# A change to a kernel

A Trainium2 kernel in raw Bass. Each change is traced through the code before it is run; then its result is given, and at the end why.

## The inputs

From the reference program:

~~~python
kernel_name = 'mk_lm_tower_d2_tok_ids256_r4_b534eb'
~~~

The reference program's inputs, by name, type and shape:

~~~text
x: int32 [16, 256]
itok_BS_0_63: int32 [16, 256]
L0_tok_move_table: float32 [250, 128]
L0_tok_pp_table: float32 [256, 32]
L0_tok_W: float32 [64, 160]
L0_tok_b: float32 [64]
L0_attn_Wk1: float32 [64, 64]
L0_attn_bk1: float32 [64]
L0_attn_Wk2: float32 [64, 64]
L0_attn_bk2: float32 [64]
L0_attn_Wq1: float32 [64, 64]
L0_attn_bq1: float32 [64]
L0_attn_Wq2: float32 [64, 64]
L0_attn_bq2: float32 [64]
L0_attn_Wv: float32 [64, 64]
L0_attn_bv: float32 [64]
L0_attn_ln_w: float32 [64]
L0_attn_ln_b: float32 [64]
L0_attn_Wo: float32 [64, 64]
L0_attn_bo: float32 [64]
L0_ffn_Wr: float32 [64, 8]
L0_ffn_br: float32 [8]
L0_ffn_ln_g: float32 [8, 64]
L0_ffn_ln_b: float32 [8, 64]
L0_ffn_W1: float32 [8, 64, 256]
L0_ffn_b1: float32 [8, 256]
L0_ffn_W2: float32 [8, 256, 64]
L0_ffn_b2: float32 [8, 64]
L1_attn_Wq: float32 [4, 64, 64]
L1_attn_Wk: float32 [4, 64, 64]
L1_attn_Wv: float32 [4, 64, 64]
L1_attn_Wo: float32 [4, 64, 64]
L1_attn_bo: float32 [4, 64]
L1_attn_ln1_g: float32 [4, 64]
L1_attn_ln1_b: float32 [4, 64]
L1_attn_W1: float32 [4, 64, 256]
L1_attn_b1: float32 [4, 256]
L1_attn_W2: float32 [4, 256, 64]
L1_attn_b2: float32 [4, 64]
L1_attn_ln2_g: float32 [4, 64]
L1_attn_ln2_b: float32 [4, 64]
L1_ffn_Wg: float32 [8, 64]
L1_ffn_bg: float32 [8]
L1_ffn_W1: float32 [8, 256, 64]
L1_ffn_b1: float32 [8, 256]
L1_ffn_W2: float32 [8, 64, 256]
L1_ffn_b2: float32 [8, 64]
~~~

## The kernel

This version passes the check below. Parts that the changes do not touch are left out, as marked.

~~~python
from contextlib import ExitStack
import concourse.bass as bass
from concourse import mybir
ALU = mybir.AluOpType
ACT = mybir.ActivationFunctionType
F32 = mybir.dt.float32
BF16 = mybir.dt.bfloat16
I32 = mybir.dt.int32
AX_X = mybir.AxisListType.X
P = 128
D = 64
S = 256
B = 16
G = 4
U = 2
GC = 512
# ... lines 17 to 19 left out
HID = 256
LAYERS = 4
DH = 8
EPS = 1e-5
PHASES = 64
MAGIC = 0x5F1FFFF9
NEWTON_A, NEWTON_B = 0.703952253, 2.38924456
# ... lines 27 to 33 stand in the diff
        self.count = [0] * 8
        self.at = {}
    def add(self, key, bank):
        self.at[key] = (bank, self.count[bank])
        self.count[bank] += 1
def plan_psum():
# ... lines 40 to 65 left out
    for g in range(G):
        plan.add(("v0", g), g % 2)
        for h in range(2):
            for jb in range(2):
                plan.add(("score", g, h, jb), 2 + 2 * h + jb)
        if 1 <= g < 3:
            plan.add(("ret", g - 1), 6 + (g - 1) % 2)
    for what, g, b in (("ret", 2, 6), ("xt", 0, 0), ("xt", 1, 7), ("o0", 0, 0), ("o0", 1, 7), ("ret", 3, 1),
                       ("xt", 2, 6), ("xt", 3, 7), ("o0", 2, 0), ("o0", 3, 1)):
        plan.add(("xt", 1, g) if what == "xt" else (what, g), b)
    def prepare(m, u, banks):
# ... lines 77 to 80 left out
        for n, key in enumerate(keys):
            plan.add(key, banks[n % len(banks)])
    def moe(m):
        prepare(m, 0, (5, 6, 7))
        plan.at["before experts", m] = list(plan.count)
# ... lines 86 to 89 left out
    plan.at["before L1"] = list(plan.count)
    moe(1)
    return plan.at
PAIRS = E // 2
STEPS = G * E
class Step:
    def __init__(self, m, u, pair, n):
        self.m, self.n, self.s, self.g = m, n, n // 2, 2 * u + n % 2
        self.ring = n % 2
        self.e = 2 * pair + self.s
        self.t = 2 * PAIRS * 4 * m + PAIRS * 4 * u + 4 * pair + n
        self.first = self.t < 2
        self.very_first = self.t == 0
# ... lines 103 to 111 stand in the diff
    def __init__(self, n):
        self.n, self.done = n, n + 1
        self.g, self.layer = n % G, n // G
        self.ring = n % 2
        self.last = self.layer == LAYERS - 1
def job_at(t, stage):
    return Job(t - stage) if 0 <= t - stage < JOBS else None
def bank_before(t, what, nth=1):
    at = [n for n, (w, _, _, k) in enumerate(BEAT) if w == what and k == nth][0]
    for back in range(1, 4 * len(BEAT)):
        ago, n = divmod(at - back, len(BEAT))
        name, stage, bank, k = BEAT[n]
        m = t + ago - stage
        if bank == BEAT[at][2] and 0 <= m < JOBS:
            return name, PER_JOB[name] * m + k
    return None, 0
class Chain:
    def __init__(self, eng, sem):
        self.eng, self.sem, self.n = eng, sem, 0
    def __call__(self, ins):
        ins.then_inc(self.sem, 1)
        self.n += 1
        return ins
    def settle(self):
        self.eng.wait_ge(self.sem, self.n)
def lm_tower(nc, a, out):
    use = plan_psum()
    ctx = ExitStack()
    with ctx:
        def sb(name, shape, dt=F32):
            return ctx.enter_context(nc.sbuf_tensor(name, shape, dt))
# ... lines 143 to 149 stand in the diff
        Cen = sb("Cen", [P, G * GC])
        Rest = sb("Rest", [P, G * GC])
        XT = sb("XT", [P, G * GC])
        mom = sb("mom", [P, G * E, 3])
        stat = sb("stat", [P, 4, G * E])
        Ph = sb("Ph", [P, G, 4 * GC])
# ... lines 156 to 158 left out
        Gk = sb("Gk", [P, 2, 2, GC])
        ff = Gk[:, :, :, :].rearrange("p a b c -> p (a b c)")[:, 0:LAYERS * (HID + P)].rearrange(
            "p (l c) -> p l c", l=LAYERS)
        Turn = Rest
        Sc = sb("Sc", [P, 2, 4, 384])
        Vt = sb("Vt", [P, G, GC])
        Hd = sb("Hd", [P, 2, 2, 2, GC])
        XE = Ph[:, 3, :]
        Acc = Rest
        w1all = Hd[0:D, :, :, :, :].rearrange("p a b c d -> p (a b c d)")[:, 0:E * HID]
        Tmp = sb("Tmp", [P, GC])
        Wb = sb("Wb", [P, 2, GC])
        Yt = Wb
        Qe = Ph[:, 0, :].rearrange("p (n c) -> p n c", n=G)
# ... lines 173 to 180 stand in the diff
        rt = sb("rt", [P, 8, UT])
        comb = sb("comb", [P, 16, 16])
        combr = sb("combr", [P, 16, 16])
        comb3 = sb("comb3", [P, 16, 3, 16], BF16)
        CT = sb("CT", [P, G * GC], BF16)
        ident = sb("ident", [P, P])
        identb = sb("identb", [P, P], BF16)
# ... lines 188 to 193 stand in the diff
        epos_i = sb("epos_i", [P, UT], I32)
        epos = sb("epos", [P, UT])
        prio_i = sb("prio_i", [P, UT * E], I32)
        prio = sb("prio", [P, UT * E])
        turn = sb("turn", [P, 8])
# ... lines 199 to 201 left out
        ppT = sb("ppT", [32, S])
# ... lines 203 to 214 left out
        rows0 = rows[:, 0:2 * D].rearrange("p (n d) -> p n d", n=2)
        bdg = sb("bdg", [P, 2, 2 * E])
        rowg = rows[:, 2 * D:2 * D + 2 * E].rearrange("p (n e) -> p n e", n=2)
        b2col = sb("b2col", [P, 2, E])
        b1all = sb("b1all", [P, 2, E, 2])
# ... lines 220 to 229 stand in the diff
        psum_full = [sem(f"psum_full{b}") for b in range(8)]
# ... lines 231 to 237 stand in the diff
        l1_means = [sem(f"l1_means{w}") for w in range(2)]
        centred = [sem(f"centred{w}") for w in range(2)]
        normed = [sem(f"normed{w}") for w in range(2)]
        w1m_in = [sem(f"w1m_in{m}") for m in range(2)]
        w2m_in = [sem(f"w2m_in{m}") for m in range(2)]
        out_done = sem("out_done")
        zeros_ready, consts_ready, ident_ready = sem("zeros_ready"), sem("consts_ready"), sem("ident_ready")
        pool_step, dve_step, act_step = sem("pool_step"), sem("dve_step"), sem("act_step")
        iota_ready, b1all_in, select_ready = sem("iota_ready"), sem("b1all_in"), sem("select_ready")
        tables_ready, onehot_ready = sem("tables_ready"), sem("onehot_ready")
        tab_lhs_ready = sem("tab_lhs_ready")
        means_ready, cen_ready, xn_ready = sem("means_ready"), sem("cen_ready"), sem("xn_ready")
        frac_ready, cs_ready, hx_ready = sem("frac_ready"), sem("cs_ready"), sem("hx_ready")
        gap_ready, tanh_ready = sem("gap_ready"), sem("tanh_ready")
        w1_scaled, comb_ready, b1_in = sem("w1_scaled"), sem("comb_ready"), sem("b1_in")
        up_made, up_read = sem("up_made"), sem("up_read")
# ... lines 254 to 259 stand in the diff
            eng.wait_ge(psum_full[b], n + 1)
        def taken(eng, key):
            b, n = use[key]
            eng.wait_ge(psum_free[b], n + 1)
        def bank_free(key):
# ... lines 265 to 267 left out
            return bank[b]
        def made(ins, key):
            ins.then_inc(psum_full[use[key][0]], 1)
        def read(ins, key):
            ins.then_inc(psum_free[use[key][0]], 1)
        def ps(key):
# ... lines 274 to 279 stand in the diff
        def l1_taken(eng, what, job):
            n = PER_JOB[what]
            eng.wait_ge(l1_read[what], n * job.n + n)
        def l1_reused(eng, what, job):
            if job.n >= 2:
                eng.wait_ge(l1_made[what], PER_JOB[what] * (job.n - 1))
# ... lines 286 to 290 left out
        def gslice(g):
            return slice(g * GC, (g + 1) * GC)
        def gsl(t, g):
            return t[:, gslice(g)]
        def usl(t, u):
            return t[:, u * UC:(u + 1) * UC].rearrange("p (t d) -> p t d", d=D)
        def tiles(t, g):
            return gsl(t, g).rearrange("p (t d) -> p t d", d=D)
        def row(ap, n=E):
            return ap.unsqueeze(1).broadcast_to([P, n, D])
        def wide(ap, n, d=D):
            return ap.unsqueeze(2).broadcast_to([P, n, d])
        @block.sync
        def _(sp):
            sp.dma_start(mtT[:, :], a["move_tableT"]).then_inc(tab_in, 16)
            sp.dma_start(tokW[:, :], a["tok_WT"][0:P, :]).then_inc(tab_in, 16)
            sp.dma_start(ppW[:, :], a["tok_WT"][P:P + 32, :]).then_inc(tab_in, 16)
            sp.dma_start(ppT[:, :], a["pp_tableT"]).then_inc(tab_in, 16)
            sp.dma_start(tokb[0:96, :], a["tok_b"].partition_broadcast(96)).then_inc(tab_in, 16)
            for g in range(G):
                sl = slice(g * UC, (g + 1) * UC)
                sp.dma_start(tok_i[:, sl], a["x"][sl].partition_broadcast(P)).then_inc(tok_in[g], 16)
                sp.dma_start(pp_i[0:96, sl], a["itok"][sl].partition_broadcast(96)).then_inc(tok_in[g], 16)
            def expert_weights(m):
                src = a[f"w1e{m}"].rearrange("e p c -> p e c")
                sp.dma_start(w1m[:, :, 0:HID + (m == 0)], src).then_inc(w1m_in[m], 16)
                sp.dma_start(w2m[:, :, :], a[f"w2e{m}"].rearrange("e p c -> p e c")).then_inc(w2m_in[m], 16)
# ... lines 318 to 329 stand in the diff
            for layer in range(LAYERS):
                sp.dma_start(ff[:, layer, HID:HID + P].rearrange("p (c d) -> p c d", c=2),
                             a["l1_W2"][layer].rearrange("(c p) d -> p c d", c=2)).then_inc(l1w_in, 16)
            sp.wait_ge(up_made, 4 * STEPS)
            sp.wait_ge(down_made, STEPS)
            expert_weights(1)
            for g in range(G):
                taken(sp, ("at", 1, g))
                for h in range(2):
                    for jb in range(2):
                        dst = out[4 * g + 2 * h + jb].rearrange("(j p) d -> p j d", p=P)
                        src = gsl(Hs, g).rearrange("p (b j k d) -> p b j k d", b=2, j=2, k=2)[:, jb, :, h, :]
                        sp.dma_start(dst, src).then_inc(out_done, 16)
            sp.wait_ge(out_done, 16 * B)
        @block.gpsimd
        def _(pool):
            step = Chain(pool, pool_step)
            gp = nc.gpsimd
            step(gp.iota(iota_i[:, :], [[0, 1]], base=0, channel_multiplier=1))
            step(gp.iota(epos_i[:, :], [[0, 4], [P, 2], [0, 2]], base=1, channel_multiplier=1))
            step(gp.iota(prio_i[:, :], [[0, UT], [-1, E]], base=E, channel_multiplier=0))
            step.settle()
            step(gp.tensor_copy(epos[:, :], epos_i[:, :]))
            step(gp.tensor_copy(prio[:, :], prio_i[:, :]))
            gp.tensor_copy(iota_f[:, 0:1], iota_i[:, :]).then_inc(iota_ready, 1)
            gp.memset(bd0[:, :, :], 0.0)
            gp.memset(bdg[:, :, :], 0.0)
            gp.memset(w_enc1[:, :, :], 0.0)
            gp.memset(w_enc2[:, :, :], 0.0)
            gp.memset(onescol[:, :], 1.0).then_inc(zeros_ready, 1)
            step(gp.memset(ident[:, :], 0.0))
            step(gp.memset(select[:, :, :], 0.0))
            step(gp.memset(headmask[:, :], 1.0))
            step(gp.memset(causal[:, :], 1.0))
            step.settle()
            gp.affine_select(out=ident[:, :], in_=ident[:, :], compare_op=ALU.not_equal, fill=1.0, base=0,
                             pattern=[[-1, P]], channel_multiplier=1).then_inc(ident_ready, 1)
            hm = headmask[:, :].rearrange("p (b c) -> p b c", c=DH)
            step(gp.affine_select(out=hm, in_=hm, compare_op=ALU.is_ge, fill=0.0, base=0,
                                  pattern=[[-DH, P // DH], [0, DH]], channel_multiplier=1))
            step.settle()
            step(gp.affine_select(out=hm, in_=hm, compare_op=ALU.is_ge, fill=0.0, base=DH - 1,
                                  pattern=[[DH, P // DH], [0, DH]], channel_multiplier=-1))
            for c in (0, 2):
# ... lines 374 to 381 stand in the diff
            gp.tensor_copy(identb[:, :], ident[:, :]).then_inc(consts_ready, 1)
            for part in range(3):
                sel = select[:, :, :].rearrange("p e (h d) -> p e h d", h=2)
                ins = gp.affine_select(out=sel, in_=sel, compare_op=ALU.not_equal, fill=1.0, base=-16 * part,
                                       pattern=[[-1, E], [-E, 2], [0, D]], channel_multiplier=1)
# ... lines 387 to 392 left out
            for u in range(U):
                pool.wait_ge(xn_ready, ln_count(0, u))
                step(gp.tensor_tensor(usl(Hs, u), usl(Hs, u), usl(Xs, u), ALU.add))
                step.settle()
                gp.tensor_tensor(usl(Hs, u), usl(Hs, u), row(rows0[:, 1, :], UT), ALU.add).then_inc(hx_ready, 1)
        @block.scalar
        def _(act):
            ac = nc.scalar
# ... lines 401 to 403 left out
            for h in range(2):
                hs = slice(h * D, (h + 1) * D)
                act.dma_start(w_enc1[hs, h, :], a["enc1"]).then_inc(enc_in, 16)
                act.dma_start(w_enc2[hs, h, :], a["enc2"][h]).then_inc(enc_in, 16)
                act.dma_start(bd0[hs, :, hs], a["Wvo"]).then_inc(enc_in, 16)
                act.dma_start(bdg[hs, :, h * E:(h + 1) * E], a["gates"]).then_inc(enc_in, 16)
# ... lines 410 to 413 left out
            act.dma_start(rows1[:, :, :, :].rearrange("p l w d -> p (l w d)"),
                          a["l1_rows"].partition_broadcast(P)).then_inc(l1_in, 16)
            for h in range(2):
                act.dma_start(b2c[h * D:(h + 1) * D, :],
                              a["l1_rows"].rearrange("(l w d) -> d l w", l=LAYERS, w=2)[:, :, 1]).then_inc(l1_in, 16)
            def xt_out(t, g):
                key = ("xt", t, g)
                full(act, key)
                if t == 0:
                    read(ac.copy(gsl(XT, g), ps(key)[:, :]), key)
                else:
                    read(ac.activation(gsl(XT, g), ps(key)[:, :], ACT.Identity, scale=v_ln0[:, 0:1],
                                       bias=v_ln0[:, 1:2]), key)
            def embed_out(g):
                full(act, ("embed", g))
                read(ac.copy(gsl(XT, g), ps(("embed", g))[:, :]), ("embed", g))
            embed_out(0)
            for g in range(G):
# ... lines 432 to 434 left out
                read(ac.copy(gsl(Hs, g), ps(("rows", g))[:, :]), ("rows", g))
                act.wait_ge(w1m_in[0], 16)
                for e in (2 * g, 2 * g + 1):
                    ac.activation(w1m[:, e, 0:HID], w1m[:, e, 0:HID], ACT.Copy,
                                  scale=w1m[:, e, HID:HID + 1]).then_inc(w1_scaled, 1)
            def gelus(u):
                for g in (2 * u, 2 * u + 1):
                    for h in range(2):
# ... lines 443 to 445 left out
                        read(ac.activation(Gk[:, g % 2, h, :], ps(("enc1", g, h))[:, :], ACT.Gelu,
                                           bias=v_b1[:, 0:1]), ("enc1", g, h))
            def tanhs(g):
                for kind in range(2):
                    for h in range(2):
# ... lines 451 to 453 left out
                        read(ac.activation(Ph[:, g, n * GC:(n + 1) * GC], ps(key)[:, :], ACT.Tanh,
# ... lines 455 to 460 left out
            xt_out(0, 2)
            xt_out(0, 3)
            tanhs(1)
            gelus(1)
# ... lines 465 to 475 stand in the diff
            for g in range(G):
                act.wait_ge(frac_ready, g + 1)
                ac.activation(Ph[:, g, :], Ph[:, g, :], ACT.Sin, scale=TWO_PI).then_inc(cs_ready, 1)
                if g >= 2:
# ... lines 480 to 486 left out
            def turned_out(m, g):
                key = ("xm", m, g)
                full(act, key)
                read(ac.copy(gsl(XT, g), ps(key)[:, :]), key)
            def tanh_gap(m, u):
                act.wait_ge(gap_ready, 2 * m + u + 1)
                ac.activation(rt[:, 6 + u, :], rt[:, 4 + u, :], ACT.Tanh, scale=0.5).then_inc(tanh_ready, 1)
            def operand_out(g):
                key = ("xe", 0, g)
                full(act, key)
                read(ac.copy(gsl(XE, g), ps(key)[:, :]), key)
            def weights_out(m, u):
                key = ("ct", m, u)
                full(act, key)
                read(ac.copy(CT[0:48, u * UC:(u + 1) * UC], ps(key)[0:48, :].bitcast(BF16)), key)
# ... lines 502 to 508 left out
            def experts(m):
                func = ACT.Gelu if m == 0 else ACT.Relu
                def hidden(st):
                    for k in range(4):
                        act.wait_ge(up_made, 4 * st.t + k + 1)
                        ac.activation(Hd[:, st.ring, k // 2, k % 2, :], bank[k][:, :], func,
# ... lines 515 to 518 left out
                    ac.copy(Wb[:, st.ring, :], bank[6][:, :]).then_inc(wb_read, 1)
# ... lines 520 to 536 left out
            scale = float(DH) ** -0.25
            def copy_out(what, job, dst):
                l1_full(act, what, job)
                ac.copy(dst, l1_bank(what)[:, :]).then_inc(l1_read[what], 1)
            def rows_out(what, job, n):
# ... lines 542 to 547 stand in the diff
                for jb in range(2):
                    c = slice(jb * S, (jb + 1) * S)
                    ins = ac.activation(Ke[:, g, c], l1_bank("k")[:, c], ACT.Exp, scale=scale,
# ... lines 551 to 557 stand in the diff
                for nth in range(1, 5):
                    l1_full(act, "fup", job, nth)
                    hc, h = (nth - 1) // 2, (nth - 1) % 2
                    ac.activation(Hd[:, job.ring, hc, h, :], l1_bank("fup", nth)[:, :], ACT.Gelu,
                                  bias=lvecs[:, job.layer, 4 + hc:5 + hc]).then_inc(l1_read["fup"], 1)
            def down_out(job):
                l1_reused(act, "yt", job)
                l1_full(act, "fdown", job)
                ac.activation(Yt[:, job.ring, :], l1_bank("fdown")[:, :], ACT.Identity,
                              bias=b2c[:, job.layer:job.layer + 1]).then_inc(l1_read["fdown"], 1)
            def beat(t):
                now, last, feed = job_at(t, 0), job_at(t, 1), job_at(t, 2)
                if now:
                    rows_out("xa", now, 0)
                if feed:
                    rows_out("xf", feed, 2)
                if last:
                    l1_reused(act, "o", last)
                    copy_out("qt", last, Qf[:, last.ring, :])
                if now:
                    keys_exp(now)
# ... lines 579 to 585 stand in the diff
                if feed:
                    down_out(feed)
            for t in range(BEATS):
                beat(t)
                if t == JOBS + 1:
# ... lines 591 to 596 left out
        def _(dve):
# ... lines 598 to 607 left out
            step(ve.tensor_tensor(turn[:, 4:5], turn[:, 3:4], iota_f[:, 0:1], ALU.subtract))
# ... lines 609 to 614 left out
            for part in range(3):
                step(ve.tensor_copy(ppR[:, part, 0:1], ppT[:, 0:1]))
                step(ve.tensor_tensor(ppR[:, part, 1:9], ppT[:, 31:249:31], ppT[:, 0:218:31], ALU.subtract))
                ins = ve.tensor_tensor(ppR[:, part, 9:10], ppT[:, 255:256], ppT[:, 248:249], ALU.subtract)
# ... lines 619 to 621 left out
            for n, rows in enumerate((P, 122)):
# ... lines 623 to 627 left out
                step(ve.tensor_tensor(tf[0:rows, 1, :], tf[0:rows, 0, :], tabs[0:rows, n, 0, :], ALU.subtract))
# ... lines 629 to 631 left out
                step(ve.tensor_tensor(tabs[0:rows, n, 2, :], tf[0:rows, 1, :], tabs[0:rows, n, 1, :], ALU.subtract))
# ... lines 633 to 642 left out
            step(ve.tensor_tensor(tf[0:96, 1, :], tf[0:96, 0, :], pptab[0:96, :], ALU.subtract))
# ... lines 644 to 647 left out
            ve.tensor_tensor(pptab[64:96, :], tf[64:96, 1, :], ppmid[64:96, :], ALU.subtract).then_inc(tables_ready, 1)
            def one_hot(g):
# ... lines 650 to 652 left out
                sl = slice(g * UC, (g + 1) * UC)
# ... lines 654 to 707 left out
            def layernorm(k, u, src, dst, eps=EPS):
# ... lines 709 to 711 left out
                ve.tensor_tensor(usl(Cen, u), usl(src, u), wide(mom[:, u * UT:(u + 1) * UT, 1], UT),
                                 ALU.subtract).then_inc(cen_ready, 1)
                r = inv_sqrt(u, eps)
                dve.wait_ge(cen_ready, mean_count(k, u))
                ve.tensor_tensor(usl(dst, u), usl(Cen, u), wide(r, UT), ALU.mult).then_inc(xn_ready, 1)
            def operand_norm(u):
                r = inv_sqrt_again(u)
                dve.wait_ge(xn_ready, ln_count(2, u))
                ve.tensor_tensor(usl(Xn, u), usl(Xs, u), wide(r, UT), ALU.mult).then_inc(xn_ready, 1)
# ... lines 721 to 748 left out
            for g in range(G):
# ... lines 750 to 755 left out
                ve.tensor_tensor(Ph[:, g, :], Ph[:, g, :], Turn[:, :], ALU.subtract).then_inc(frac_ready, 1)
# ... lines 757 to 812 left out
            def route_second(u):
# ... lines 814 to 817 left out
                ve.tensor_tensor(rt[:, 4 + u, :], rt[:, 0, :], rt[:, 1, :], ALU.subtract).then_inc(gap_ready, 1)
            def route_weights(m, u):
# ... lines 820 to 835 left out
                ve.tensor_tensor(comb3[:, cs, 2, :], combr[:, cs, :], comb3[:, cs, 1, :],
                                 ALU.subtract).then_inc(comb_ready, 1)
                dve.wait_ge(comb_ready, 2 * m + u + 1)
            def weigh(st):
# ... lines 840 to 846 left out
                if not st.opens:
                    ve.tensor_tensor(gsl(Acc, st.g), gsl(Acc, st.g), Tmp[:, :], ALU.add).then_inc(acc_done, 1)
                    dve.wait_ge(acc_done, st.added)
            def mixed(m, g):
                key = ("at", m, g)
                full(dve, key)
                read(ve.tensor_tensor(gsl(Hs, g), gsl(Hs, g), ps(key)[:, :], ALU.add), key)
# ... lines 854 to 860 left out
            layernorm(2, 0, Hs, Xs)
# ... lines 862 to 869 left out
            layernorm(2, 1, Hs, Xs)
# ... lines 871 to 889 left out
            layernorm(4, 0, Hs, Xs)
# ... lines 891 to 899 left out
            kstep, qstep, rstep = Chain(dve, keys_step), Chain(dve, queries_step), Chain(dve, root_step)
            def keys_max(job):
                g = job.g
                l1_full(dve, "k", job)
                kstep(ve.tensor_reduce(ksm[:, g, 0, :], l1_bank("k")[:, :].rearrange("p (b t) -> p b t", b=2),
                                       AX_X, ALU.max))
                kstep.settle()
                ve.tensor_scalar(ksm[:, g, 1, :], ksm[:, g, 0, :], -(float(DH) ** -0.25), None,
                                 ALU.mult).then_inc(negm_ready, 1)
            def keys_sum(job):
                g = job.g
                l1_taken(dve, "k", job)
                kstep(ve.reciprocal(ksm[:, g, 3, :], ksm[:, g, 2, :]))
# ... lines 913 to 926 stand in the diff
            def queries_inverse(job):
                qstep.settle()
                qstep(ve.reciprocal(small[:, job.g, 2, :], small[:, job.g, 1, :]))
            def queries_norm(job):
                qstep.settle()
                ve.tensor_tensor(heads(Qe, job.g), heads(Qe, job.g), wide(small[:, job.g, 2, :], D, DH),
# ... lines 933 to 951 stand in the diff
                    c = (job.g * E + t) * D
                    ve.bn_stats(l1mom[:, ring, w, t:t + 2, :].rearrange("p t s -> p (t s)"),
                                Xs[:, c:c + 2 * D].rearrange("p (t d) -> p d t", t=2)).then_inc(l1_means[w], 1)
            def centre(job, w, ring, nth):
                dve.wait_ge(l1_means[w], 4 * nth)
                ve.tensor_tensor(tiles(Cen, job.g), tiles(Xs, job.g), wide(l1mom[:, ring, w, :, 1], E),
                                 ALU.subtract).then_inc(centred[w], 1)
            def roots(attn, feed):
                lo = 0 if feed else E
                v, y, z, w = (l1stat[:, k, lo:2 * E] for k in range(4))
                dve.wait_ge(l1_means[1], 4 * attn.done)
                if feed:
                    dve.wait_ge(l1_means[0], 4 * feed.done)
                var = l1mom[:, attn.ring, :, :, :].rearrange("p w e s -> p (w e) s")[:, lo:2 * E, 2]
# ... lines 966 to 968 left out
            def scaled(job, w, nth):
                rstep.settle()
                dve.wait_ge(centred[w], nth)
                ve.tensor_tensor(tiles(Xn, job.g), tiles(Cen, job.g), wide(l1stat[:, 2, w * E:(w + 1) * E], E),
                                 ALU.mult).then_inc(normed[w], 1)
            def finished(g):
                l1_taken(dve, "yt", Job(JOBS - G + g))
                step(ve.tensor_tensor(gsl(Hs, g), gsl(Hs, g), gsl(Xs, g), ALU.add))
            def beat(t):
                now, attn, feed = job_at(t, 0), job_at(t, 1), job_at(t, 2)
                old = job_at(t, 3)
                if old and old.last:
# ... lines 981 to 1000 stand in the diff
                    scaled(old, 0, old.done)
                if attn:
                    scaled(attn, 1, attn.done)
                if t == JOBS:
                    step.settle()
                    layernorm(5, 0, Hs, Xn)
                if now:
# ... lines 1008 to 1021 stand in the diff
            for t in range(1, BEATS - 1):
                beat(t)
                if t == JOBS:
                    route_scores(1, 0)
# ... lines 1026 to 1051 left out
        def _(pe):
            te = nc.tensor
            def col(g, j):
                return slice(g * GC + j * P, g * GC + (j + 1) * P)
            def transpose4(key, src):
                dst = bank_free(key)
                for j in range(4):
                    ins = te.transpose(dst[:, j * P:(j + 1) * P], src[:, j * P:(j + 1) * P], ident[:, :])
                made(ins, key)
            def xt(t, g, src):
                pe.wait_ge(xn_ready, ln_count(t, g // 2))
                transpose4(("xt", t, g), gsl(src, g))
            pe.wait_ge(tab_in, 5 * 16)
            pe.wait_ge(tab_lhs_ready, 1)
            for n, (lhs, rhs, rows) in enumerate(((mtT[:, 0:P], tokW, P), (mtT[:, P:250], tokW, 122),
                                                  (ppR[:, :, :], ppW, 96))):
                dst = bank_free(("table", n))
                made(te.matmul(dst[0:rows, 0:D], lhs, rhs[:, :], start=True, stop=True), ("table", n))
            def bias_through_w1():
                pe.wait_ge(b1_in, 32)
                dst = bank_free(("b1", 0))
                for e in range(E):
                    for hc in range(2):
                        c = e * HID + hc * P
                        ins = te.matmul(dst[:, 2 * e + hc:2 * e + hc + 1], w1all[:, c:c + P], blnT[:, e:e + 1],
# ... lines 1077 to 1080 left out
            def embed(g):
# ... lines 1082 to 1086 left out
                for n, (table, hot) in enumerate(terms):
                    for h in range(2):
                        ins = te.matmul(dst[h * D:(h + 1) * D, :], table, hot[:, h * GC:(h + 1) * GC],
# ... lines 1090 to 1201 left out
            def operands_in(m, u):
                keys = [("xe" if m == 0 else "xm", m, g) for g in (2 * u, 2 * u + 1)] + [("ct", m, u)]
                last = {}
                for key in keys:
                    b, n = use[key]
                    last[b] = n + 1
                for b, c in last.items():
                    pe.wait_ge(psum_free[b], c)
            def experts(m):
                operand = XE if m == 0 else XT
                def up(st):
                    for k in range(4):
                        hs = slice(k % 2 * D, (k % 2 + 1) * D)
                        if not st.very_first:
                            pe.wait_ge(up_read, 4 * st.t + k - 3)
                        te.matmul(bank[k][:, :], w1m[hs, st.e, k // 2 * P:(k // 2 + 1) * P],
                                  operand[hs, gslice(st.g)], start=True, stop=True).then_inc(up_made, 1)
                    if not st.very_first:
                        pe.wait_ge(wb_read, st.t)
                    te.matmul(bank[6][:, :], select[:, st.e, :], CT[:, gslice(st.g)], start=True,
                              stop=True).then_inc(wb_made, 1)
                def down(st):
# ... lines 1224 to 1226 left out
                    for hc in range(2):
                        for h in range(2):
                            ins = te.matmul(bank[4 + st.ring][h * D:(h + 1) * D, :],
                                            w2m[:, st.e, hc * D:(hc + 1) * D],
                                            Hd[:, st.ring, hc, h, :], start=(hc == 0), stop=(hc == 1))
                    ins.then_inc(down_made, 1)
                def turn_back(g):
                    last = Step(m, g // 2, PAIRS - 1, 2 + g % 2)
                    pe.wait_ge(acc_done, last.added)
                    transpose4(("at", m, g), gsl(Acc, g))
# ... lines 1237 to 1269 left out
            prepare(0, 0)
            experts(0)
            for b in range(8):
                pe.wait_ge(psum_free[b], use["before L1"][b])
            def l1_free(t, what, nth=1):
                name, count = bank_before(t, what, nth)
                if name is not None:
                    pe.wait_ge(l1_read[name], count)
                return l1_bank(what, nth)
            def turn(t, what, src):
                dst = l1_free(t, what)
# ... lines 1281 to 1322 stand in the diff
                    dst = l1_free(t, "fup", nth)
                    hc, h = (nth - 1) // 2, (nth - 1) % 2
                    hs = slice(h * D, (h + 1) * D)
                    te.matmul(dst[:, :], ff[hs, job.layer, hc * P:(hc + 1) * P], XT[hs, gslice(job.g)], start=True,
                              stop=True).then_inc(l1_made["fup"], 1)
            def feed_down(t, job):
                dst = l1_free(t, "fdown")
                l1_taken(pe, "fup", job)
                for hc in range(2):
                    for h in range(2):
                        ins = te.matmul(dst[h * D:(h + 1) * D, :], ff[:, job.layer, HID + hc * D:HID + (hc + 1) * D],
                                        Hd[:, job.ring, hc, h, :], start=(hc == 0), stop=(hc == 1))
                ins.then_inc(l1_made["fdown"], 1)
            def beat(t):
                now, last, feed, old = (job_at(t, stage) for stage in range(4))
                if now:
                    pe.wait_ge(normed[0], now.done)
                    turn(t, "xa", gsl(Xn, now.g))
                if feed:
                    pe.wait_ge(normed[1], feed.done)
                    turn(t, "xf", gsl(Xn, feed.g))
# ... lines 1344 to 1364 stand in the diff
                    feed_down(t, feed)
                if now:
                    context(t, now)
            pe.wait_ge(l1w_in, L1_WEIGHTS * 16)
            for t in range(BEATS):
                beat(t)
                if t == JOBS + 1:
                    pe.wait_ge(l1_read["xa"], JOBS)
                    pe.wait_ge(l1_read["kt"], JOBS)
                    pe.wait_ge(l1_read["m"], JOBS)
                    pe.wait_ge(l1_read["fup"], 4 * JOBS)
# ... lines 1376 to 1378 left out
            for what, n in PER_JOB.items():
                pe.wait_ge(l1_read[what], n * JOBS)
            turn_weights(1, 0)
            experts(1)
def kernel(**inputs):
# ... lines 1384 to 1388 left out
        return np.concatenate(xs, axis=axis)
    def twice(w1, *more):
        return cat(cat(w1, w1, axis=1), *(cat(v, v)[:, :, None] for v in more))
# ... lines 1392 to 1396 left out
    arrays = {
# ... lines 1398 to 1413 left out
        "l1_attn": cat(n[l1 + "Wq"], n[l1 + "Wk"], n[l1 + "Wv"], n[l1 + "Wo"]),
        "l1_W1": n[l1 + "W1"], "l1_W2": n[l1 + "W2"],
        "l1_vecs": cat(
            cat(*[np.stack([n[l1 + v] for v in ("ln1_g", "ln1_b", "ln2_g", "ln2_b")], -1)] * 2, axis=1),
            n[l1 + "b1"].reshape(LAYERS, 2, P).transpose(0, 2, 1)).transpose(1, 0, 2),
# ... lines 1419 to 1426 left out
    out = nc.dram_tensor("out_0", (B, S, D), F32, kind="ExternalOutput").ap()
# ... lines 1428 to 1430 left out
~~~

## The check

Each version is built for the chip and then run in the instruction-level simulator with its race detector on. The run must end, and the outputs must be finite and agree with the reference within bounds. A version can fail by a data race, a semaphore race, a deadlock, NaN or inf, wrong values, a read of memory that it has not written, or a refusal by the build. The simulator fills memory that was never written with NaN and refuses most reads of bytes that still belong to an earlier tile. The race detector takes semaphore waits and drains, with what follows from them, as order. Queue order serves between TensorE's matmuls and transposes, except in the row-tile case below; on another engine it does not order a compute instruction's write after an earlier compute instruction's read, whatever the distance. It also counts as data races, when nothing orders them, two engines on one PSUM bank and 32-partition quadrant, reads included; two matmuls from different row tiles of one tiling mode into one bank and quadrant; and two Pool instructions in which different Q7 cores both read or both write the same 16 partitions, the cores being counted from each operand's start partition. A wait on an engine's compute instruction covers its earlier compute instructions. Most reads of SBUF or PSUM bytes last written under another tensor's name are refused, padding included.

## Change 1, to the kernel above

~~~diff
--- before.py
+++ after.py
@@ -27,7 +27,7 @@
 ROUND = float(3 * 2 ** 22)
 VEC_DMAS = 3
 L1_DMAS = 4
-L1_WEIGHTS = 14
+L1_WEIGHTS = 8
 TWO_PI = 6.283185
 class PsumPlan:
     def __init__(self):
@@ -103,9 +103,10 @@
         self.opens = self.e == 0
         self.added = (PAIRS * 4 - 2) * (2 * m + u) + max(4 * pair + n - 1, 0)
 JOBS = LAYERS * G
-BEAT = (("xa", 0, 5, 1), ("xf", 2, 0, 1), ("yt", 3, 2, 1), ("m", 1, 7, 1), ("k", 0, 4, 1), ("qt", 1, 0, 1),
-        ("q", 0, 3, 1), ("o", 1, 0, 1), ("fup", 2, 1, 1), ("fup", 2, 7, 2), ("fup", 2, 6, 3), ("fup", 2, 2, 4),
-        ("v", 0, 1, 1), ("kt", 0, 7, 1), ("fdown", 2, 3, 1), ("ctx", 0, 1, 1))
+BEAT = (("xa", 0, 5, 1), ("xf", 2, 0, 1), ("yt", 3, 1, 1), ("k", 0, 5, 1), ("m", 1, 6, 1), ("qt", 1, 4, 1),
+        ("qv", 0, 0, 1), ("qv", 0, 1, 2), ("o", 1, 2, 1), ("o", 1, 3, 2),
+        ("fup", 2, 7, 1), ("fup", 2, 4, 2), ("fup", 2, 6, 3), ("fup", 2, 3, 4),
+        ("kt", 0, 6, 1), ("fdown", 2, 4, 1), ("ctx", 0, 7, 1))
 PER_JOB = {what: max(n for w, _, _, n in BEAT if w == what) for what, *_ in BEAT}
 BEATS = JOBS + 3
 class Job:
@@ -143,7 +144,8 @@
         def sem(name):
             return ctx.enter_context(nc.semaphore(name))
         ctx.enter_context(nc.allow_non_contiguous_dma("small vectors and weights, once"))
-        bank = [ctx.enter_context(nc.psum_tensor(f"bank{b}", [P, GC], F32)) for b in range(8)]
+        banks = ctx.enter_context(nc.psum_tensor("banks", [P, 8, GC], F32))
+        bank = [banks[:, b, :] for b in range(8)]
         Hs = sb("Hs", [P, G * GC])
         Xs = sb("Xs", [P, G * GC])
         Xn = sb("Xn", [P, G * GC])
@@ -173,8 +175,8 @@
         Ke = Ph[:, 1, :].rearrange("p (n c) -> p n c", n=G)
         Kt = Ph[:, 2, 0:UC].rearrange("p (n c) -> p n c", n=2)
         Qf = Ph[:, 2, UC:2 * UC].rearrange("p (n c) -> p n c", n=2)
-        Cm = sb("Cm", [P, 2, 2, P])
-        Mm = sb("Mm", [P, 2, 2, P])
+        Cm = sb("Cm", [P, 2, 2, D])
+        Mm = sb("Mm", [P, 2, 2, D])
         small = sb("small", [P, G, 3, D])
         ksm = sb("ksm", [P, G, 4, 2])
         route = sb("route", [P, 8, UT * E])
@@ -188,6 +190,7 @@
         select = sb("select", [P, E, P], BF16)
         onescol = sb("onescol", [P, 1])
         headmask = sb("headmask", [P, P])
+        mask = sb("mask", [P, D])
         causal = sb("causal", [P, 384])
         iota_i = sb("iota_i", [P, 1], I32)
         iota_f = sb("iota_f", [P, 4])
@@ -220,10 +223,10 @@
         blnT = sb("blnT", [D, E])
         w1m = sb("w1m", [P, E, HID + 4])
         w2m = sb("w2m", [P, E, P])
-        bd1 = sb("bd1", [P, LAYERS, 4, P])
+        w4 = sb("w4", [P, LAYERS, 4 * D])
         lvecs = sb("lvecs", [P, LAYERS, 6])
         b2c = sb("b2c", [P, LAYERS])
-        boB = sb("boB", [P, LAYERS, P])
+        boB = sb("boB", [P, LAYERS, D])
         l1mom = sb("l1mom", [P, 2, 2, E, 3])
         l1stat = sb("l1stat", [P, 4, 2 * E])
         rows1 = sb("rows1", [P, LAYERS, 2, D])
@@ -231,7 +234,7 @@
         psum_free = [sem(f"psum_free{b}") for b in range(8)]
         tok_in = [sem(f"tok_in{g}") for g in range(G)]
         tab_in, enc_in, vec_in, l1_in = sem("tab_in"), sem("enc_in"), sem("vec_in"), sem("l1_in")
-        l1w_in, l1_zeros, bo_ready = sem("l1w_in"), sem("l1_zeros"), sem("bo_ready")
+        l1w_in, bo_ready = sem("l1w_in"), sem("bo_ready")
         keys_step, queries_step, root_step = sem("keys_step"), sem("queries_step"), sem("root_step")
         l1_made = {what: sem(f"{what}_made") for what in PER_JOB}
         l1_read = {what: sem(f"{what}_read") for what in PER_JOB}
@@ -254,6 +257,7 @@
         wb_made, wb_read = sem("wb_made"), sem("wb_read")
         down_made, down_read, acc_done = sem("down_made"), sem("down_read"), sem("acc_done")
         negm_ready, qe_ready, qn_ready = sem("negm_ready"), sem("qe_ready"), sem("qn_ready")
+        shifted = sem("shifted")
         block = ctx.enter_context(nc.Block())
         def full(eng, key):
             b, n = use[key]
@@ -274,6 +278,9 @@
             return bank[use[key][0]]
         def l1_bank(what, nth=1):
             return bank[[b for w, _, b, k in BEAT if w == what and k == nth][0]]
+        def qv_part(w):
+            b = [b for what, _, b, k in BEAT if what == "qv" and k == 1][0]
+            return banks[:, b:b + 2, :].rearrange("p h (j w d) -> p j h w d", j=4, w=2)[:, :, :, w, :]
         def l1_full(eng, what, job, nth=None):
             n = PER_JOB[what]
             eng.wait_ge(l1_made[what], n * job.n + (nth or n))
@@ -318,12 +325,9 @@
             sp.dma_start(w1all, a["w1all"]).then_inc(b1_in, 16)
             sp.dma_start(blnT[:, :], a["blnT"]).then_inc(b1_in, 16)
             expert_weights(0)
-            sp.wait_ge(l1_zeros, 1)
-            for layer in range(LAYERS):
-                for h in range(2):
-                    hs = slice(h * D, (h + 1) * D)
-                    sp.dma_start(bd1[hs, layer, :, hs],
-                                 a["l1_attn"][layer].rearrange("d (w n) -> d w n", w=4)).then_inc(l1w_in, 16)
+            for h in range(2):
+                sp.dma_start(w4[h * D:(h + 1) * D, :, :],
+                             a["l1_attn"].rearrange("l d c -> d l c")).then_inc(l1w_in, 16)
             full(sp, ("enc2", 3, 1, 1))
             for h in range(2):
                 sp.dma_start(ff[h * D:(h + 1) * D, :, 0:HID], a["l1_W1"].rearrange("l d n -> d l n")).then_inc(l1w_in, 16)
@@ -374,8 +378,6 @@
                 tri = causal[:, c * P:(c + 1) * P]
                 step(gp.affine_select(out=tri, in_=tri, compare_op=ALU.is_ge, fill=0.0, base=0,
                                       pattern=[[1, P]], channel_multiplier=-1))
-            gp.memset(boB[:, :, :], 0.0)
-            gp.memset(bd1[:, :, :, :], 0.0).then_inc(l1_zeros, 1)
             gp.memset(comb3[:, :, :, :], 0.0)
             gp.memset(CT[:, :], 0.0)
             pool.wait_ge(ident_ready, 1)
@@ -465,11 +467,7 @@
             tanhs(2)
             tanhs(3)
             act.wait_ge(l1_in, L1_DMAS * 16)
-            act.wait_ge(l1_zeros, 1)
-            for h in range(2):
-                hs = slice(h * D, (h + 1) * D)
-                ac.activation(boB[hs, :, hs], rows1[hs, :, 0, :], ACT.Copy,
-                              scale=1.0 / (D // DH)).then_inc(bo_ready, 1)
+            ac.activation(boB[:, :, :], rows1[:, :, 0, :], ACT.Copy, scale=1.0 / (D // DH)).then_inc(bo_ready, 1)
             def retrieved(g):
                 full(act, ("ret", g))
                 read(ac.copy(gsl(Xn, g), ps(("ret", g))[:, :]), ("ret", g))
@@ -542,6 +540,9 @@
                 l1_full(act, what, job)
                 ac.activation(gsl(XT, job.g), l1_bank(what)[:, :], ACT.Identity, scale=lvecs[:, job.layer, n:n + 1],
                               bias=lvecs[:, job.layer, n + 1:n + 2]).then_inc(l1_read[what], 1)
+            def values_out(job):
+                act.wait_ge(shifted, job.done)
+                ac.copy(Vt[:, job.g, :].rearrange("p (j h d) -> p j h d", j=4, h=2), qv_part(1)).then_inc(l1_read["qv"], 2)
             def keys_exp(job):
                 g = job.g
                 act.wait_ge(negm_ready, job.done)
@@ -551,7 +552,7 @@
                                         bias=ksm[:, g, 1, jb:jb + 1], accum_out=ksm[:, g, 2, jb:jb + 1])
                 ins.then_inc(l1_read["k"], 1)
             def queries_exp(job):
-                l1_taken(act, "q", job)
+                act.wait_ge(shifted, job.done)
                 ac.activation(Qe[:, job.g, :], Qe[:, job.g, :], ACT.Exp, scale=scale).then_inc(qe_ready, 1)
             def hidden_out(job):
                 l1_reused(act, "fdown", job)
@@ -579,7 +580,7 @@
                 if feed:
                     hidden_out(feed)
                 if now:
-                    copy_out("v", now, Vt[:, now.g, :])
+                    values_out(now)
                     l1_reused(act, "ctx", now)
                     copy_out("kt", now, Kt[:, now.ring, :])
                     queries_exp(now)
@@ -913,14 +914,16 @@
             def heads(t, g):
                 return t[:, g, :].rearrange("p (n d) -> p n d", d=DH)
             def queries_max(job):
-                l1_full(dve, "q", job)
-                q = l1_bank("q")[:, :].rearrange("p (n d) -> p n d", d=DH)
-                qstep(ve.tensor_reduce(small[:, job.g, 0, :], q, AX_X, ALU.max))
+                l1_full(dve, "qv", job)
+                q = qv_part(0).rearrange("p j h (n d) -> p j h n d", d=DH)
+                qstep(ve.tensor_reduce(small[:, job.g, 0, :].rearrange("p (j h n) -> p j h n", j=4, h=2), q, AX_X, ALU.max))
             def queries_shift(job):
                 qstep.settle()
-                q = l1_bank("q")[:, :].rearrange("p (n d) -> p n d", d=DH)
-                ve.tensor_tensor(heads(Qe, job.g), q, wide(small[:, job.g, 0, :], D, DH),
-                                 ALU.subtract).then_inc(l1_read["q"], 1)
+                q = qv_part(0).rearrange("p j h (n d) -> p j h n d", d=DH)
+                top = small[:, job.g, 0, :].rearrange("p (j h n) -> p j h n", j=4, h=2)
+                ve.tensor_tensor(Qe[:, job.g, :].rearrange("p (j h n d) -> p j h n d", j=4, h=2, d=DH), q,
+                                 top.unsqueeze(4).broadcast_to([P, 4, 2, DH, DH]),
+                                 ALU.subtract).then_inc(shifted, 1)
             def queries_sum(job):
                 dve.wait_ge(qe_ready, job.done)
                 qstep(ve.tensor_reduce(small[:, job.g, 1, :], heads(Qe, job.g), AX_X, ALU.add))
@@ -933,19 +936,25 @@
                                  ALU.mult).then_inc(qn_ready, 1)
             def context_out(job):
                 l1_full(dve, "ctx", job)
-                ve.tensor_tensor(Cm[:, job.ring, :, :], l1_bank("ctx")[:, 0:S].rearrange("p (b n) -> p b n", b=2),
-                                 headmask[:, :].unsqueeze(1).broadcast_to([P, 2, P]),
+                ve.tensor_tensor(Cm[:, job.ring, :, :], l1_bank("ctx")[:, 0:P].rearrange("p (b n) -> p b n", b=2),
+                                 mask[:, :].unsqueeze(1).broadcast_to([P, 2, D]),
                                  ALU.mult).then_inc(l1_read["ctx"], 1)
             def mix_out(job):
                 kstep.settle()
                 l1_full(dve, "m", job)
                 for jb in range(2):
-                    ins = ve.scalar_tensor_tensor(Mm[:, job.ring, jb, :], l1_bank("m")[:, jb * P:(jb + 1) * P],
+                    ins = ve.scalar_tensor_tensor(Mm[:, job.ring, jb, :], l1_bank("m")[:, jb * D:(jb + 1) * D],
                                                   ksm[:, job.g, 3, jb:jb + 1], boB[:, job.layer, :], ALU.mult, ALU.add)
                 ins.then_inc(l1_read["m"], 1)
-            def add_out(what, job):
-                l1_full(dve, what, job)
-                ve.tensor_tensor(gsl(Xs, job.g), gsl(Xs, job.g), l1_bank(what)[:, :], ALU.add).then_inc(l1_read[what], 1)
+            def feed_in(job):
+                l1_full(dve, "yt", job)
+                ve.tensor_tensor(gsl(Xs, job.g), gsl(Xs, job.g), l1_bank("yt")[:, :], ALU.add).then_inc(l1_read["yt"], 1)
+            def attn_in(job):
+                b = [b for what, _, b, k in BEAT if what == "o" and k == 1][0]
+                l1_full(dve, "o", job)
+                x = gsl(Xs, job.g).rearrange("p (j h e) -> p h j e", j=4, h=2)
+                ve.tensor_tensor(x, x, banks[:, b:b + 2, 0:S].rearrange("p h (j e) -> p h j e", j=4),
+                                 ALU.add).then_inc(l1_read["o"], 2)
             def measure(what, job, w, ring):
                 l1_taken(dve, what, job)
                 for t in range(0, E, 2):
@@ -981,20 +990,21 @@
                     old = None
                 if now:
                     keys_max(now)
+                if attn:
+                    mix_out(attn)
                 if old:
                     measure("yt", old, 0, old.ring)
                 if now:
                     queries_max(now)
+                if attn:
+                    attn_in(attn)
                 if old:
                     centre(old, 0, old.ring, old.done)
+                if attn:
+                    measure("o", attn, 1, attn.ring)
                 if now:
                     queries_shift(now)
                 if attn:
-                    add_out("o", attn)
-                if now:
-                    keys_sum(now)
-                if attn:
-                    measure("o", attn, 1, attn.ring)
                     roots(attn, old)
                     centre(attn, 1, attn.ring, attn.done)
                 if old:
@@ -1008,14 +1018,15 @@
                     queries_sum(now)
                     context_out(now)
                     queries_inverse(now)
+                    keys_sum(now)
                     queries_norm(now)
                 if feed:
-                    add_out("yt", feed)
+                    feed_in(feed)
                     if feed.last:
                         finished(feed.g)
-                if now:
-                    mix_out(now)
-            dve.wait_ge(bo_ready, 2)
+            step(ve.tensor_tensor(mask[:, :], headmask[:, 0:D], headmask[:, D:P], ALU.add))
+            step.settle()
+            dve.wait_ge(bo_ready, 1)
             beat(0)
             layernorm(4, 1, Hs, Xs)
             first_norms(1)
@@ -1281,42 +1292,57 @@
                 for j in range(4):
                     ins = te.transpose(dst[:, j * P:(j + 1) * P], src[:, j * P:(j + 1) * P], ident[:, :])
                 ins.then_inc(l1_made[what], 1)
-            def project(t, what, job, w):
-                dst = l1_free(t, what)
+            def queries_values(t, job):
+                for h in range(2):
+                    l1_free(t, "qv", h + 1)
+                w = w4[:, job.layer, :].rearrange("p (w n) -> p w n", w=4)
                 for j in range(4):
-                    ins = te.matmul(dst[:, j * P:(j + 1) * P], XT[:, col(job.g, j)], bd1[:, job.layer, w, :],
-                                    start=True, stop=True)
-                ins.then_inc(l1_made[what], 1)
+                    for h in range(2):
+                        hs = slice(h * D, (h + 1) * D)
+                        ins = te.matmul(l1_bank("qv", h + 1)[:, j * P:(j + 1) * P], XT[hs, col(job.g, j)],
+                                        w[hs, 0:3:2, :], start=True, stop=True)
+                ins.then_inc(l1_made["qv"], 2)
             def keys(t, job):
                 l1_taken(pe, "xa", job)
                 dst = l1_free(t, "k")
-                te.matmul(dst[:, :], bd1[:, job.layer, 1, :], gsl(XT, job.g), start=True,
-                          stop=True).then_inc(l1_made["k"], 1)
+                for h in range(2):
+                    hs = slice(h * D, (h + 1) * D)
+                    ins = te.matmul(dst[hs, :], w4[hs, job.layer, D:2 * D], XT[hs, gslice(job.g)], start=True, stop=True)
+                ins.then_inc(l1_made["k"], 1)
             def context(t, job):
                 l1_taken(pe, "kt", job)
-                l1_taken(pe, "v", job)
+                l1_taken(pe, "qv", job)
                 dst = l1_free(t, "ctx")
                 for jb in range(2):
                     for jj in range(2):
-                        c = slice((2 * jb + jj) * P, (2 * jb + jj + 1) * P)
-                        ins = te.matmul(dst[:, jb * P:(jb + 1) * P], Vt[:, job.g, c], Kt[:, job.ring, c],
-                                        start=(jj == 0), stop=(jj == 1))
+                        j = 2 * jb + jj
+                        for h in range(2):
+                            ins = te.matmul(dst[h * D:(h + 1) * D, jb * D:(jb + 1) * D],
+                                            Vt[:, job.g, (2 * j + h) * D:(2 * j + h + 1) * D],
+                                            Kt[:, job.ring, (2 * j + h) * D:(2 * j + h + 1) * D],
+                                            start=(jj == 0), stop=(jj == 1))
                 ins.then_inc(l1_made["ctx"], 1)
             def mix(t, job):
                 l1_taken(pe, "ctx", job)
                 dst = l1_free(t, "m")
                 for jb in range(2):
-                    ins = te.matmul(dst[:, jb * P:(jb + 1) * P], Cm[:, job.ring, jb, :], bd1[:, job.layer, 3, :],
-                                    start=True, stop=True)
+                    for h in range(2):
+                        hs = slice(h * D, (h + 1) * D)
+                        ins = te.matmul(dst[hs, jb * D:(jb + 1) * D], Cm[hs, job.ring, jb, :],
+                                        w4[hs, job.layer, 3 * D:4 * D], start=True, stop=True)
                 ins.then_inc(l1_made["m"], 1)
             def attend(t, job):
                 l1_taken(pe, "m", job)
                 l1_taken(pe, "qt", job)
-                dst = l1_free(t, "o")
+                for h in range(2):
+                    l1_free(t, "o", h + 1)
                 for j in range(4):
-                    ins = te.matmul(dst[:, j * P:(j + 1) * P], Qf[:, job.ring, j * P:(j + 1) * P],
-                                    Mm[:, job.ring, j // 2, :], start=True, stop=True)
-                ins.then_inc(l1_made["o"], 1)
+                    for h in range(2):
+                        hs = slice(h * D, (h + 1) * D)
+                        ins = te.matmul(l1_bank("o", h + 1)[:, j * D:(j + 1) * D],
+                                        Qf[hs, job.ring, j * P:(j + 1) * P], Mm[hs, job.ring, j // 2, :],
+                                        start=True, stop=True)
+                ins.then_inc(l1_made["o"], 2)
             def feed_up(t, job):
                 l1_taken(pe, "xf", job)
                 for nth in range(1, 5):
@@ -1344,21 +1370,19 @@
                 if old:
                     l1_taken(pe, "fdown", old)
                     turn(t, "yt", Yt[:, old.ring, :])
-                if last:
-                    mix(t, last)
                 if now:
                     keys(t, now)
                 if last:
+                    mix(t, last)
                     pe.wait_ge(qn_ready, last.done)
                     turn(t, "qt", Qe[:, last.g, :])
                 if now:
-                    project(t, "q", now, 0)
+                    queries_values(t, now)
                 if last:
                     attend(t, last)
                 if feed:
                     feed_up(t, feed)
                 if now:
-                    project(t, "v", now, 2)
                     l1_taken(pe, "k", now)
                     turn(t, "kt", Ke[:, now.g, :])
                 if feed:
~~~

### Trace

1. The diff in order.
- `L1_WEIGHTS` goes 14 to 8.
- `BEAT` gets new banks. `q` and `v` merge into `qv` (banks 0, 1), and `o` takes banks 2, 3.
- The eight PSUM tensors become one `banks`.
- `Cm`, `Mm` and `boB` halve, `bd1` becomes `w4`, and `mask` is new.
- `l1_zeros` goes and `shifted` comes, along with `qv_part`.
- The SP weight DMAs become two, and the Pool memsets of `boB` and `bd1` go.
- ACT: one `boB` write, `values_out`, and `queries_exp` on `shifted`.
- DVE: strided `qv` reads, `mask`, `attn_in`, `feed_in`, with `mix_out`, `keys_sum` and `queries_shift` moved.
- PE: 64-row matmuls and a new call order.

2. Does the PE order match `BEAT`, as `bank_before` needs? The `beat` calls run xa, xf, yt, keys, mix, qt, qv, o, fup 1 to 4, kt, fdown, ctx. `BEAT` lists the same order.

3. Bank reuse at a middle beat, t=8.
- Bank 5: k(8) waits for xa(8), and xa(9) waits for k(8).
- Bank 0: qv1(8) waits for xf(6), and xf(7) at beat 9 waits `l1_read["qv"]` >= 2*8+1=17. The ACT copy adds 2, reaching 18.
- Bank 1: qv2(8) waits for yt(5), and the next yt waits for 18.
- Bank 4: qt(7) after fdown(5), fup2(6) after qt(7), fdown(6) after fup2.
- Bank 6: m(7) after kt(7), fup3(6) after m, kt(8) after fup3.
- Bank 7: fup1(6) after ctx(7), ctx(8) after fup1.
- Bank 3: o2(7) after fup4(5), fup4(6) after o2, count 2*7+2=16.
- Bank 2: o1(7) waits 2*6+1=13.

All of these are met by +1 or +2 from one reader each.

4. Two engines read `qv`. Does the single increment cover both? `queries_shift` ends `.then_inc(shifted, 1)`. `values_out` does `act.wait_ge(shifted, job.done)`, then increments `l1_read["qv"]` by 2. The DVE reads precede the ACT read, so no DVE/ACT bank collision remains and PE waits for both. `k` works the same way through `negm_ready`.

5. Row tiles. In `queries_values` and `attend`, h=0 and h=1 write separate banks. In `keys` and `mix`, rows `hs` write partitions `hs`, so quadrants 0-1 and 2-3. `context` has K=128 throughout. No two row tiles of one tiling mode share a bank and quadrant.

6. Accumulation in `context`: for jb=0, the starts for h=0 and h=1 fall in different quadrants, then jj=1 adds. The jb=1 starts clear bits only after jb=0 has finished. The Trainium skill's PSUM page makes the zero region bank x written quadrants, with the data kept, so jb=0's sums survive.

7. Values. A turned chunk j has partitions (h,d) and columns of tokens. `w[hs, 0:3:2, :]` picks slots 0 and 2, Wq and Wv. The bank h columns are (j,w,d), and `qv_part` yields j,h,d, the layout of `Vt` and `Qe`. Kt columns (2j+h)*64 match Vt. ctx is [v,k] per h; `mix` gives [k,n] at partitions `hs`, matching `ksm`. `mask` sums two disjoint diagonal blocks: 1 where (p mod 64)//8 equals d//8. `boB` holds bo/8 on each of 64 rows; each token's queries sum to 8 over eight heads, giving bo. `attn_in` maps (h,j,e) to Xs with h first on both sides. The numbers agree.

8. Is there a cycle in the new DVE order? At beat t, `keys_max` needs k, whose PE waits are xa reads by ACT. `mix_out(attn)` needs m, which needs ctx(t-1), read in DVE beat t-1. `attn_in` needs `attend`, after qt and qv. Here qt needs `qn_ready` from beat t-1, and qv2 needs the read of yt(t-3), done by `feed_in` at the end of DVE beat t-1. That yt is PE work early in beat t; its waits, `normed[0]`, `normed[1]` and ACT reads, all come before `feed_in`. ACT `hidden_out` needs fup4, which needs `attn_in`, ahead of `queries_shift`. No cycle appears.

9. First and last trips. Beat 0 has only `now`: `shifted` reaches 1 and ctx(0) forms. Beat 16 has attn=15, so `mix_out` brings m to 16. At PE t=17, yt(14) frees DVE's `feed_in(14)` before `route_scores(1, 0)`. `prepare(1,0)` uses banks 5, 6, 7. Of these, k(15) was waited by the kt turn and ctx(15) by `mix`; xa, kt, m and fup are waited explicitly.

10. WAR on same-engine buffers. `small[g,0]` is rewritten four jobs later, after `qe_ready`, which follows `shifted`. `ksm[g,3]` is rewritten after `mix_out` of job n-4 went through PE's `attend` and DVE's `l1_full` of o. `Mm` ring: m(n) follows `attend(n-2)` on PE. `Cm` ring: ctx(n) follows `mix(n-2)`. `l1mom` slot w=1 was released by the `centred[1]` wait in `scaled`. Qf's `l1_reused` waits 2*(n-1), exactly o through job n-2. All ordered.

11. DMA count: two for `w4`, two for W1, four for W2, which is 8, matching `L1_WEIGHTS`. `w4` is written whole on both partition halves and has no earlier writer, so dropping the `l1_zeros` wait exposes nothing there. `boB` is written whole after the `l1_in` wait, and `bo_ready` gets 1 for a wait of 1.

12. Does `mask` read `headmask` too soon? It runs just before `beat(0)`, after `route_weights` has written `comb3`, which Pool memsets after the headmask instructions. The DVE wait on `consts_ready` is in left-out lines. The early `comb3` writes need that same order in the printed flow, so the new read appears covered. `step.settle()` closes mask before `context_out`.

13. Legality. `queries_shift` names four free dimensions. The Trainium skill's page on DVE operands gives tensor_tensor three 3-D patterns. For q, n (step 8, count 8) and d (step 1) merge to 64 contiguous, leaving j,h,64. `top` merges to 64 steps plus a zero-step 8, and the output is contiguous. Each fits three, if the builder merges each pattern separately, which no printed line shows. The reduce has j,h,n,d: four, with no tensor_tensor layout involved. Each DVE instruction has one PSUM input, matmul outputs stay inside one 2 KiB bank, and SBUF use shrinks.

14. Weighing: order, values and counts close. The riskiest access is the two-bank `qv` read shared by DVE and ACT, closed by `act.wait_ge(shifted, job.done)`. Residual risk lies in the operand dimension count of step 13 and the left-out wait of step 12. The forecast is a pass.

Verdict before the run: it passes the check (chance of passing: 80 in 100).

### Result

The version passed the check. It also gave the right result on a Trainium2 chip.

## Why change 1 passed

A near version failed with a data race:

~~~text
PsumBankConflict: PSUM bank conflict (core 0): Activation READ(banks) and the earlier DVE READ(banks) both use PSUM bank 0, partitions 0-31, and nothing orders them: the earlier instruction is DVE instruction #387 and engine Activation is only synchronized with DVE instructions through #386.
Prior Instruction I-2285 : DVE TensorReduce wait:S[qv_made]>=2 out=[dt.float32@small_set:[[768, 128], [1, 64]]] in=[dt.float32@banks_set:[[4096, 128], [128, 4], [512, 2], [8, 8], [1, 8]]] op=AluOpType.max axis=AxisListType.X  update:S[queries_step]++1
[cut]
~~~

From that version to this one:

~~~diff
--- before.py
+++ after.py
@@ -542,5 +542,5 @@
                               bias=lvecs[:, job.layer, n + 1:n + 2]).then_inc(l1_read[what], 1)
             def values_out(job):
-                l1_full(act, "qv", job)
+                act.wait_ge(shifted, job.done)
                 ac.copy(Vt[:, job.g, :].rearrange("p (j h d) -> p j h d", j=4, h=2), qv_part(1)).then_inc(l1_read["qv"], 2)
             def keys_exp(job):
@@ -1287,6 +1287,4 @@
                 if name is not None:
                     pe.wait_ge(l1_read[name], count)
-                if name == "qv":
-                    pe.wait_ge(shifted, (count + 1) // 2)
                 return l1_bank(what, nth)
             def turn(t, what, src):
~~~

The riskiest place is banks 0 and 1. DVE reads the query columns in `queries_max` and `queries_shift`. ACT reads the value columns of the same banks in `values_out`. The columns are disjoint, but the check's PSUM rule and the Trainium skill's PSUM page both go by bank and quadrant, reads included.

`act.wait_ge(shifted, job.done)` keeps the reads apart. `shifted` rises when `queries_shift` completes. That instruction follows `queries_max` through `qstep.settle()`, so both DVE reads are done before the ACT copy.

The near version waited with `l1_full(act, "qv", job)`, which shows only that PE has written. Its message names ACT reading `banks` against DVE instruction #387, a TensorReduce max with `wait:S[qv_made]>=2` and `update:S[queries_step]++1`. That is the reduce of `queries_max`. ACT was synchronized with DVE only through #386.

The new wait also makes the dropped PE wait on `shifted` unnecessary. `l1_read["qv"]` rises by 2 only after the ACT copy, which itself follows `shifted`, so PE's wait on it covers both readers before `xf` or `yt` reuses a bank. The skill page reports this read-with-read collision as a hardware error with wrong data on trn2. The near version on a chip: not run.

The trace in hindsight. The forecast was right. Step 4 decided it: two engines read `qv`, and the `shifted` wait orders ACT after DVE and lets one increment release the banks. Recounted: 17 and 18 for `qv`, 13 and 16 for `o`, 2+2+4=8 weight DMAs. Step 12 rested on left-out lines for the order of `headmask`. Step 13 rested on a guess that the builder merges dimensions. The pass settles both for this version: the race check accepted the `mask` read, and the build accepted the four-dimension operands.

To carry over. When one PSUM bank and quadrant comes to hold two results read by different engines, check that one reader is ordered after the other's last read, not just after the matmul. Then check that the semaphore PE waits on before reuse follows both reads.
